# A change to a kernel

A Trainium2 kernel in raw Bass. Each change is traced through the code before it is run; then its result is given, and at the end why.

## The inputs

From the reference program:

~~~python
kernel_name = 'mk_conv_seq_d2_conv_nchw256_258f44'
~~~

The reference program's inputs, by name, type and shape:

~~~text
x: float32 [4, 256, 64, 64]
L0_conv_theta_w: float32 [128, 256]
L0_conv_theta_b: float32 [128]
L0_conv_phi_w: float32 [128, 256]
L0_conv_phi_b: float32 [128]
L0_conv_g_w: float32 [128, 256]
L0_conv_g_b: float32 [128]
L0_conv_w_w: float32 [256, 128]
L0_conv_w_b: float32 [256]
L0_conv_gamma: float32 [256]
L0_conv_beta: float32 [256]
L1_conv_theta_w: float32 [32, 256]
L1_conv_theta_b: float32 [32]
L1_conv_phi_w: float32 [32, 256]
L1_conv_phi_b: float32 [32]
L1_conv_g_w: float32 [128, 256]
L1_conv_g_b: float32 [128]
L1_conv_out_w: float32 [256, 128]
L1_conv_out_b: float32 [256]
L1_conv_gamma: float32 [1]
~~~

## The kernel

This version passes the check below. Parts that the changes do not touch are left out, as marked.

~~~python
from contextlib import ExitStack
import concourse.bass as bass
from concourse import mybir
F32 = mybir.dt.float32
F32R = mybir.dt.float32r
ALU = mybir.AluOpType
ACT = mybir.ActivationFunctionType
AX = mybir.AxisListType
P = 128
B, C, HW = 4, 256, 4096
W_IMG = 64
KT = C // P
CH = 512
NC = HW // CH
NP = B * NC
TL = CH // P
J = HW // 4
JC = J // P
D = C // 8
DV = C // 2
W1 = 2 * D + DV
PCH = CH // 4
NS = NP * TL
LEAD = 11
AHEAD = 2 * TL
LAG = 2
BN_EPS = 1e-5
EXP_LN_SET = 6
XRING = 8
XTR = 4
XSR = LEAD + 2
GPRING = 4
# ... lines 33 to 35 left out
O_E = O_HL + 1024
O_T1 = O_E + KT * C2
O_VT = O_T1 + C
O_VE = O_VT + C
O_A = O_VE + C2
O_GB = O_A + KT * C
O_Q = O_GB + P
O_R = O_Q + KT * C2
O_JUNK = O_R + C2
O_CST = O_JUNK + KT * C
O_T32, O_GWO = 12288, 14336
O_WP = O_CST
O_WG = O_WP + C
O_WTB = O_WG + C
O_WWT = O_WTB + C2
O_WW = O_WWT + C
O_EW = O_WW + C
O_WO = O_EW + KT * (C + W1)
O_BGB = O_WO + C
O_END = O_BGB + P
O_V, O_SU, O_SW = 0, B * C2, B * C2 + C + W1
EW = C + W1
XG = C + DV
W_XH, W_XL, W_GH, W_GL, W_TA, W_TB, W_SET = 0, KT * C, 2 * KT * C, 2 * KT * C + KT * DV, 2 * KT * XG, 2 * KT * XG + KT * P, 2 * KT * XG + 2 * KT * P
W_X = W_GH
S_M, S_Q, S_CW, S_U, S_MU, S_DEV, S_VAR, S_S, S_D, S_FB, S_BT, S_BG, S_GB, S_RT, S_AM, S_ONE, S_W = \
    0, 8, 16, 32, 40, 42, 50, 52, 54, 62, 70, 74, 78, 80, 82, 90, 91
V_WB, V_GAM, V_BETA, V_BO, V_BTP, V_BG, V_G, V_BP, V_W = 0, 2, 4, 6, 8, 9, 10, 11, 12
STAGES = 5
def nonlocal_then_attention(nc, xT_in, x, wp, wgT, wtb, wwT, ww, ew, woT, bgB, cols, eye, out):
    with ExitStack() as ctx:
        def sb(name, shape, dt=F32):
            return ctx.enter_context(nc.sbuf_tensor(name, shape, dt))
        def sem(name):
            return ctx.enter_context(nc.semaphore(name))
        with nc.sbuf_tensor("first", [P, XSR * 2 * KT * CH], F32) as first:
            pass
        with nc.sbuf_tensor("first_r", [P, XSR * 2 * KT * CH], F32R) as first_r:
            pass
        xs = sb("xs", [P, XSR, 2, KT, CH], F32R)
        xt_in = first[:, 0:XRING * KT * CH].rearrange("p (s t c) -> p s t c", s=XRING, t=TL)
# ... lines 77 to 100 left out
        ident = sb("ident", [P, P])
# ... lines 102 to 110 left out
        psum = ctx.enter_context(nc.psum_tensor("psum", [P, 8, 512], F32))
        B_E2, B_E1, B_O, B_TG, B_Y = 0, 2, 4, 5, 6
        scr_theta = nc.dram_tensor("scr_theta", [NP, 2 * D, CH], F32)
        scr_phi = nc.dram_tensor("scr_phi", [B, 2, D, J], F32)
        scr_shift = nc.dram_tensor("scr_shift", [NP, 2 * TL, P], F32)
        scr_w = nc.dram_tensor("scr_w", [2, P, W_SET], F32)
# ... lines 117 to 120 left out
        acc_done = sem("acc_done")
        dacc = sem("dacc")
# ... lines 123 to 140 left out
        w_mm = sem("w_mm")
        w_sum = sem("w_sum")
        w_hi = sem("w_hi")
        w_lo = sem("w_lo")
# ... lines 145 to 194 left out
        def mid(off, n):
            return first[:, off:off + n]
        def cst(off, n):
            return first[:, off:off + n]
        def kk(ap):
            return ap.rearrange("p (k n) -> p k n", k=KT)
        wgT_s, ww_s, ew_s = kk(cst(O_WG, C)), kk(cst(O_WW, C)), kk(cst(O_EW, KT * EW))
# ... lines 202 to 205 left out
        su_s, sw_s = ef[:, O_SU:O_SU + EW], kk(ef[:, O_SW:O_SW + C])
        def v_s(b):
            return ef[:, O_V + C2 * b:O_V + C2 * b + C + 1]
        def acc(b):
            return mid(O_ACC + 1024 * (b % 2), 1024).rearrange("p (t c) -> p t c", t=TL)
        dacc_s = mid(O_DACC, 1024).rearrange("p (t c) -> p t c", t=TL)
        def s1_s(b):
            return mid(O_S1 + 512 * (b % 2), 512)
        def hl_s(b):
            return mid(O_HL + 512 * (b % 2), 512)
        def t32(b):
            return mid(O_T32 + KT * EW * (b % 2), KT * EW)
        def xT(n):
            return xT_half[n % XTR // 2][:, n % 2]
        def smc(off, n=1, parts=P):
            return sm[0:parts, off:off + n]
        def wmid(b, off, n):
            if b < 2:
                return wset[:, b, off:off + n]
            return ptf[:, (b - 2) * W_SET + off:(b - 2) * W_SET + off + n]
        const_loads = ((ident[:], eye), (vc[:], cols), (cst(O_WP, C), wp), (wtb_s, wtb), (cst(O_WG, C), wgT), (cst(O_BGB, P), bgB),
                       (cst(O_WWT, C), wwT), (cst(O_WW, C), ww), (cst(O_EW, KT * EW), ew), (cst(O_WO, C), woT))
        N_CONST = len(const_loads)
        POOL_CHUNKS = (0, 1, 3, 4, 6, 7)
        DVE_CHUNKS = (2, 5)
        def parts(p):
            if p < LEAD and p % 2 == 1:
                return oh[0:D], ol[0:D], oh[D:2 * D, 0:PCH], ol[D:2 * D, 0:PCH]
            return tph[0:D], tpl[0:D], phh[D:2 * D], phl[D:2 * D]
        def wait_saved(engine, p):
            if p >= 0:
                engine.wait_ge(tp_saved[p % 2], 64 * (p // 2 + 1))
        def last_with_parts(p):
            return p - 2 if p < LEAD else p - 1
        def theta_bank(p):
            return B_TG if p >= LEAD else B_O + p % 2
        def g_bank(p):
            return B_TG if p >= LEAD else B_Y
        def turned_g(p):
            return psum[:, B_TG if p >= NC else B_Y + 1, 0:P]
        def turned_shift(m):
            return psum[0:2 * TL, B_TG if m >= 1 else B_Y + 1, 0:P]
        def energy_banks(e):
            o = B_E2 if e < AHEAD - 1 and e % 2 == 1 else B_E1
            return psum[:, o:o + 2]
        block = ctx.enter_context(nc.Block())
        @block.sync
        def _(sp):
            for n in range(NP):
                b, c = divmod(n, NC)
                if n >= XRING:
                    m = n - XRING
                    sp.wait_ge(tr_lo, m + 1)
                    if c in POOL_CHUNKS:
                        sp.wait_ge(acc_done, NC * (m // NC) + c + 1)
                    else:
                        sp.wait_ge(dacc, m // NC + 1)
                sp.dma_start(xt_in[:, n % XRING], xT_v[b, c]).then_inc(xin[n % XRING], 16)
                if n >= 2 and n - 2 < N_CONST:
                    sp.dma_start(*const_loads[n - 2]).then_inc(consts, 16)
            def load_x(p):
                b, c = divmod(p, NC)
                if p >= 2:
                    sp.wait_ge(xs_lo, p - 1)
                sp.dma_start(xstage[:, p % 2], x_v[b, :, :, c * CH:(c + 1) * CH]).then_inc(xst[p % 2], 16)
            def save_tp(p):
                b, c = divmod(p, NC)
                th_h, th_l, ph_h, ph_l = parts(p)
                sp.wait_ge(th_lo, p + 1)
                sp.dma_start(scr_theta[p, 0:D], th_h.bitcast(F32)).then_inc(tp_saved[p % 2], 16)
                sp.dma_start(scr_theta[p, D:2 * D], th_l.bitcast(F32)).then_inc(tp_saved[p % 2], 16)
                sp.wait_ge(phi_lo, p + 1)
                sp.dma_start(scr_phi[b, 0, :, c * PCH:(c + 1) * PCH], ph_h.bitcast(F32)).then_inc(tp_saved[p % 2], 16)
                sp.dma_start(scr_phi[b, 1, :, c * PCH:(c + 1) * PCH], ph_l.bitcast(F32)).then_inc(tp_saved[p % 2], 16)
            def load_theta(m):
                if m >= TH4:
                    sp.wait_ge(e2_mm, TL * (m - TH4 + 1))
                wait_saved(sp, m)
                sp.dma_start(theta4[0:2 * D, m % TH4].bitcast(F32), scr_theta[m]).then_inc(th4[m % TH4], 16)
                sp.dma_start(theta4[2 * D:3 * D, m % TH4].bitcast(F32), scr_theta[m, 0:D]).then_inc(th4[m % TH4], 16)
            def load_phi(b):
                wait_saved(sp, NC * (b + 1) - 2)
                wait_saved(sp, NC * (b + 1) - 1)
                if b >= 2:
                    sp.wait_ge(e2_mm, TL * NC * (b - 1))
                for q in range(3):
                    sp.dma_start(phi4[D * q:D * (q + 1), b % 2].bitcast(F32), scr_phi[b, q // 2]).then_inc(ph4, 16)
            def row_shift(m):
                sp.wait_ge(sh_ev, m + 1)
                sp.dma_start(scr_shift[m], shiftT[:]).then_inc(sh_saved, 16)
                sp.wait_ge(sh_saved, 16 * (m + 1))
                sp.dma_start(theta4[3 * D:3 * D + 2, m % TH4].bitcast(F32),
                             scr_shift[m].rearrange("(h r) n -> h (r n)", h=2)).then_inc(sh_row[m % TH4], 16)
            load_x(0)
            load_x(1)
            for p in range(LEAD):
                load_x(p + 2)
                if p >= 1:
                    save_tp(p - 1)
                if p == NC + 1:
                    load_phi(0)
                    for m in range(3):
                        load_theta(m)
                if p == LEAD - 1:
                    sp.wait_ge(w_lo, B)
                    sp.dma_start(scr_w.rearrange("a p n -> p a n"),
                                 ptf[:, 0:2 * W_SET].bitcast(F32).rearrange("p (a n) -> p a n", a=2)).then_inc(w_saved, 16)
            save_tp(LEAD - 1)
            row_shift(0)
            for t in range(NP + 2):
                p = t + LEAD
                if t >= 2:
                    b, c = divmod(t - 2, NC)
                    sp.wait_ge(y_ev, KT * (t - 1))
# ... lines 320 to 340 left out
        def _(pool):
            nc.gpsimd.memset(smc(S_ONE), 1.0 / HW).then_inc(ones_set, 1)
            pool.wait_ge(ones_set, 1)
            nc.gpsimd.memset(phi4[3 * D:3 * D + 2].bitcast(F32), 1.0).then_inc(one_rows, 1)
            pool.wait_ge(one_rows, 1)
            for n in range(NP):
                b, c = divmod(n, NC)
                if c == 1:
                    pool.wait_ge(xin[(n - 1) % XRING], 16 * ((n - 1) // XRING + 1))
                    pool.wait_ge(xin[n % XRING], 16 * (n // XRING + 1))
                    if b >= 2:
                        pool.wait_ge(tsum, b - 1)
                    nc.gpsimd.tensor_tensor(acc(b), xt_in[:, (n - 1) % XRING], xt_in[:, n % XRING], ALU.add).then_inc(acc_done, 2)
                elif c in POOL_CHUNKS and c > 1:
                    pool.wait_ge(xin[n % XRING], 16 * (n // XRING + 1))
                    pool.wait_ge(acc_done, NC * b + (2 if c == 3 else c if c != 6 else 5))
                    nc.gpsimd.tensor_tensor(acc(b), acc(b), xt_in[:, n % XRING], ALU.add).then_inc(acc_done, 2 if c - 1 in DVE_CHUNKS else 1)
            def split_hi(p):
                pool.wait_ge(xst[p % 2], 16 * (p // 2 + 1))
                if p >= XSR:
                    pool.wait_ge(xp_mm, KT * (p - XSR + 1))
                nc.gpsimd.tensor_scalar(xs[:, p % XSR, 0], xstage[:, p % 2], 1.0, 1.0, ALU.mult, ALU.mult).then_inc(xs_hi, 1)
            def split_lo(p):
                pool.wait_ge(xs_hi, p + 1)
                pool.wait_ge(xs_lo, p)
                nc.gpsimd.tensor_tensor(xs[:, p % XSR, 1], xstage[:, p % 2], xs[:, p % XSR, 0], ALU.subtract).then_inc(xs_lo, 1)
            def theta_hi(p):
                pool.wait_ge(th_sum, p + 1)
                wait_saved(pool, last_with_parts(p))
                nc.gpsimd.tensor_scalar(parts(p)[0], tp[0:D], 1.0, 1.0, ALU.mult, ALU.mult).then_inc(th_hi, 1)
            def theta_lo(p):
                pool.wait_ge(th_hi, p + 1)
                nc.gpsimd.tensor_tensor(parts(p)[1], tp[0:D], parts(p)[0], ALU.subtract).then_inc(th_lo, 1)
            def split_phi(p):
                pool.wait_ge(phi_pool, p + 1)
                wait_saved(pool, last_with_parts(p))
                if p >= 1:
                    pool.wait_ge(g_bias, p)
                nc.gpsimd.tensor_scalar(parts(p)[2], phip[D:2 * D], 1.0, 1.0, ALU.mult, ALU.mult).then_inc(phi_hi, 1)
                pool.wait_ge(phi_hi, p + 1)
                nc.gpsimd.tensor_tensor(parts(p)[3], phip[D:2 * D], parts(p)[2], ALU.subtract).then_inc(phi_lo, 1)
                pool.wait_ge(phi_lo, p + 1)
            def bias_g(p):
                pool.wait_ge(g_raw, p + 1)
                if p >= GPRING:
                    pool.wait_ge(gt_mm, p - GPRING + 1)
                b = p // NC
                nc.gpsimd.tensor_scalar(gpool[:, p % GPRING], graw[:], smc(S_BG + b), 0.0, ALU.add, ALU.add).then_inc(g_bias, 1)
            def probs_hi(s):
                pool.wait_ge(ex2, s + 1)
                if s >= 2:
                    pool.wait_ge(pv_mm, s - 1)
                if s == 0:
                    pool.wait_ge(w_saved, 16)
                nc.gpsimd.tensor_scalar(pT[:, s % 2, 0], expT[:, s % 2], 1.0, 1.0, ALU.mult, ALU.mult).then_inc(pt_hi, 1)
            for p in range(LEAD):
                theta_lo(p)
# ... lines 398 to 415 left out
        def _(act):
            def gram_out(b):
                act.wait_ge(gram_mm, NC * (b + 1))
                if b >= 2:
                    act.wait_ge(mid_ev, STAGES * (b - 2) + 1)
                for m in range(KT):
                    ins = nc.scalar.activation(kk(hl_s(b))[:, m], psum[:, 4 + 2 * (b % 2) + m, 256:512], ACT.Copy, scale=1.0 / HW)
                ins.then_inc(gram_hl, 1)
            for n in range(NP):
                act.wait_ge(xin[n % XRING], 16 * (n // XRING + 1))
                if n >= XTR:
                    act.wait_ge(gram_mm, n - XTR + 1)
                nc.scalar.copy(xT(n)[:, :, 0], xt_in[:, n % XRING]).then_inc(tr_hi, 1)
                if n % NC == 1 and n > NC:
                    gram_out(n // NC - 1)
            gram_out(B - 1)
            def split_hi(p):
                act.wait_ge(xst[p % 2], 16 * (p // 2 + 1))
                if p < 2:
                    act.wait_ge(gram_mm, NP)
                if p == 6:
                    act.wait_ge(w_lo, B)
                    act.wait_ge(wo_done, 1)
                nc.scalar.copy(xs[:, p % XSR, 0], xstage[:, p % 2]).then_inc(xs_hi, 1)
            def theta_hi(p):
                act.wait_ge(th_sum, p + 1)
                wait_saved(act, last_with_parts(p))
                nc.scalar.copy(parts(p)[0], tp[0:D]).then_inc(th_hi, 1)
            def y_out(t, m):
                b = t // NC
                act.wait_ge(y_mm, KT * t + m + 1)
                if m == 0 and t >= 1:
                    act.wait_ge(stored, 16 * t)
                nc.scalar.activation(ostage[:, m], psum[:, B_Y + m], ACT.Identity,
                                     bias=smc(S_FB + 2 * b + m)).then_inc(y_ev, 1)
            def theta_out(p):
                b = p // NC
                act.wait_ge(th_mm, p + 1)
                if p >= 1:
                    act.wait_ge(th_lo, p)
                    act.wait_ge(phi_pool, p)
                else:
                    act.wait_ge(bias_ev, 1)
                nc.scalar.activation(tp[:], psum[0:2 * D, theta_bank(p)], ACT.Identity,
                                     bias=smc(S_BT + b, 1, 2 * D)).then_inc(th_sum if p < LEAD else th_half, 1)
            def turned_g_hi(p):
                act.wait_ge(gt_mm, p + 1)
                nc.scalar.copy(gT[:, 0, 0, p], turned_g(p)).then_inc(gt_hi, 1)
            def weight_hi(b):
                act.wait_ge(w_sum, b + 1)
                nc.scalar.copy(kk(wmid(b, W_TA, KT * P))[:, :, 0:2 * D], kk(t32(b))[:, :, XG:EW])
                nc.scalar.copy(kk(wmid(b, W_GH, KT * DV)), kk(t32(b))[:, :, C:XG])
                nc.scalar.copy(kk(wmid(b, W_XH, KT * C)), kk(t32(b))[:, :, 0:C]).then_inc(w_hi, 1)
            def exponent1(e):
                m, r = divmod(e, TL)
                act.wait_ge(mx, e + 1)
                if r == 0 and m >= 2:
                    act.wait_ge(ln_done, m - 1)
                nc.scalar.activation(energy_banks(e), energy_banks(e), ACT.Exp, bias=nmax[:, m % 2, r:r + 1],
                                     accum_out=den[:, m % 2, r:r + 1]).then_inc(ex1, 1)
                if r == TL - 1:
                    act.wait_ge(ex1, e + 1)
                    if m >= 1:
                        act.wait_ge(sh_all, m)
                    nc.scalar.activation(lnden[:], den[:, m % 2], ACT.Ln).then_inc(ln_done, 1)
            def exponent2(s):
                act.wait_ge(e2_mm, s + 1)
                if s >= 2:
                    act.wait_ge(pt_lo, s - 1)
                nc.scalar.activation(expT[:, s % 2], psum[:, B_E2:B_E2 + 2], ACT.Exp).then_inc(ex2, 1)
            def attn_hi(t):
                act.wait_ge(pv_mm, TL * (t + 1))
                if t >= 1:
                    act.wait_ge(y_mm, KT * t)
                else:
                    wait_saved(act, LEAD - 2)
                nc.scalar.copy(oh[:], psum[:, B_O]).then_inc(o_hi, 1)
            act.wait_ge(variance, 1)
            nc.scalar.activation(smc(S_RT, 2), smc(S_VAR, 2), ACT.Sqrt).then_inc(root, 1)
            nc.scalar.add_instruction(mybir.InstLoadActFuncSet(name=nc.get_next_instruction_name(), act_func_set_id=EXP_LN_SET))
            split_hi(0)
            weight_hi(0)
            split_hi(1)
            for p in range(LEAD):
                theta_out(p)
                theta_hi(p)
                if p + 2 < LEAD:
                    split_hi(p + 2)
                if 2 <= p <= NC + 1:
                    turned_g_hi(p - 2)
                if 1 <= p < B:
                    weight_hi(p)
            for e in range(AHEAD - 1):
                exponent1(e)
            for s in range(NS + LAG + 4):
                t, q = divmod(s, TL)
                p = t + LEAD
                if s < NS:
                    exponent2(s)
                if s + AHEAD - 1 < NS:
                    exponent1(s + AHEAD - 1)
# ... lines 517 to 525 left out
        def _(pe):
            def split_product(o, wh, wl, vh, vl, start, stop):
                nc.tensor.matmul(o, wh, vh, start=start, stop=False)
                nc.tensor.matmul(o, wl, vh, start=False, stop=False)
                return nc.tensor.matmul(o, wh, vl, start=False, stop=stop)
            def gram(n):
                b, c = divmod(n, NC)
                pe.wait_ge(tr_lo, n + 1)
                if c == 0 and b >= 2:
                    pe.wait_ge(gram_ev, b - 1)
                for t in range(TL):
                    hl = xT(n)[:, t].rearrange("p h c -> p (h c)")
                    for m in range(KT):
                        ins = nc.tensor.matmul(psum[:, 4 + 2 * (b % 2) + m, m * P:2 * C], hl[:, m * P:(m + 1) * P],
                                               hl[:, m * P:2 * C], start=(c == 0 and t == 0), stop=(c == NC - 1 and t == TL - 1))
                ins.then_inc(gram_mm, 1)
# ... lines 542 to 583 left out
            def theta_phi_product():
                pe.wait_ge(consts, 16 * N_CONST)
                for m in range(KT):
                    nc.tensor.matmul(psum[:, m, 0:C + 1], wp_s[:, m * P:(m + 1) * P], wtb_s, start=True, stop=True)
                nc.tensor.matmul(psum[0:1, 2, 0:C + 1], vc[:, V_BP:V_BP + 1], wtb_s, start=True, stop=True).then_inc(q_mm, 1)
            for n in range(NP):
                gram(n)
# ... lines 591 to 598 left out
            for m in range(KT):
                nc.tensor.transpose(psum[:, B_E1, m * P:(m + 1) * P], sw_s[:, m], ident[:])
            for m in range(KT):
                ins = nc.tensor.matmul(psum[:, B_E1, C:EW], sw_s[:, m], ew_s[:, m, C:EW], start=(m == 0), stop=(m == KT - 1))
            ins.then_inc(su_mm, 1)
            def bias_product():
                pe.wait_ge(d_ready, 1)
                d_v = smc(S_D, 2 * B).rearrange("p (b m) -> p b m", m=2)
                for m in range(KT):
                    nc.tensor.matmul(psum[0:2 * D, B_Y, 0:B], ew_s[:, m, XG:EW], d_v[:, :, m], start=(m == 0), stop=(m == KT - 1))
                for m in range(KT):
                    ins = nc.tensor.matmul(psum[:, B_Y, B:2 * B], ew_s[:, m, C:XG], d_v[:, :, m], start=(m == 0), stop=(m == KT - 1))
                ins.then_inc(bias_mm, 1)
            def weight_product(b):
                if b == 0:
                    pe.wait_ge(su_ev, 1)
                else:
                    pe.wait_ge(w_sum, b)
                for m in range(KT):
                    ins = nc.tensor.matmul(psum[:, B_E1 + m, 0:EW], v_s(b)[:, m * P:(m + 1) * P], su_s, start=True, stop=True)
                ins.then_inc(w_mm, 1)
            def project_theta(p, shifts=0):
                b = p // NC
                pe.wait_ge(xs_lo, p + 1)
                if p % NC == 0:
                    if b < 2:
                        pe.wait_ge(w_lo, b + 1)
                    else:
                        pe.wait_ge(wp_back, 16 * (b - 1))
                if p >= LEAD:
                    pe.wait_ge(sh_ev, shifts)
                elif p >= 2:
                    pe.wait_ge(th_sum, p - 1)
                o, w, x = psum[:, theta_bank(p)], wset[:, b % 2], xs[:, p % XSR]
                for k in range(KT):
                    if p < LEAD:
                        ta = w[:, W_TA + k * P:W_TA + (k + 1) * P]
                        ins = split_product(o[0:2 * D], ta[:, 0:2 * D], ta[:, 2 * D:4 * D], x[:, 0, k], x[:, 1, k], k == 0, k == KT - 1)
                        continue
                    nc.tensor.matmul(o, w[:, W_TA + k * P:W_TA + (k + 1) * P], x[:, 0, k], start=(k == 0), stop=False)
                    ins = nc.tensor.matmul(o, w[:, W_TB + k * P:W_TB + (k + 1) * P], x[:, 1, k], start=False, stop=(k == KT - 1))
                ins.then_inc(th_mm, 1)
            def project_g(p):
                b = p // NC
                if p >= LEAD:
                    pe.wait_ge(th_sum, p + 1)
                elif p >= 1:
                    pe.wait_ge(g_raw, p)
                else:
                    pe.wait_ge(bias_ev, 1)
                o, w, x = psum[:, g_bank(p)], wset[:, b % 2], xs[:, p % XSR]
                for k in range(KT):
                    ins = split_product(o, w[:, W_GH + k * DV:W_GH + (k + 1) * DV], w[:, W_GL + k * DV:W_GL + (k + 1) * DV],
                                        x[:, 0, k], x[:, 1, k], k == 0, k == KT - 1)
                ins.then_inc(g_mm, 1)
            def turn_g(p, gs, shifts):
                pe.wait_ge(g_bias, p + 1)
                if p >= 1:
                    pe.wait_ge(gt_lo, p)
                if gs > 0:
                    pe.wait_ge(g_raw, gs)
                if shifts > 0:
                    pe.wait_ge(sh_ev, shifts)
                nc.tensor.transpose(turned_g(p), gpool[:, p % GPRING], ident[:]).then_inc(gt_mm, 1)
            def turn_shift(m, turned, gs):
                pe.wait_ge(sh_two, m + 1)
                pe.wait_ge(gt_lo, turned)
                if gs > 0:
                    pe.wait_ge(g_raw, gs)
                if m >= 1:
                    pe.wait_ge(sh_ev, m)
                nc.tensor.transpose(turned_shift(m), shift2[:].rearrange("p h r -> p (h r)"), ident[:]).then_inc(sh_mm, 1)
            def energies1(e):
                m, r = divmod(e, TL)
                b = m // NC
                if r == 0:
                    pe.wait_ge(th4[m % TH4], 32 * (m // TH4 + 1))
                    if m % NC == 0:
                        pe.wait_ge(ph4, 48 * (b + 1))
                if e >= AHEAD - 1:
                    pe.wait_ge(ex1, e)
                elif e >= 2:
                    pe.wait_ge(ex1, e - 1)
                else:
                    pe.wait_ge(w_sum, B)
                for h in range(2):
                    ins = nc.tensor.matmul(energy_banks(e)[:, h], theta4[0:3 * D, m % TH4, r * P:(r + 1) * P],
                                           phi4[0:3 * D, b % 2, h * CH:(h + 1) * CH], start=True, stop=True)
                ins.then_inc(e1_mm, 1)
            def energies2(s):
                t, q = divmod(s, TL)
                b = t // NC
                if q == 0:
                    pe.wait_ge(sh_row[t % TH4], 16 * (t // TH4 + 1))
                if s >= 1:
                    pe.wait_ge(ex2, s)
                else:
                    pe.wait_ge(one_rows, 1)
                    pe.wait_ge(ex1, AHEAD - 2)
# ... lines 698 to 712 left out
                for jj in range(2):
                    ins = split_product(psum[:, B_O], gT[:, b % 2, 0, 2 * q + jj], gT[:, b % 2, 1, 2 * q + jj],
                                        pT[:, s % 2, 0, jj], pT[:, s % 2, 1, jj],
                                        q == 0 and jj == 0, q == TL - 1 and jj == 1)
                ins.then_inc(pv_mm, 1)
            def x1_part(t, m):
                b = t // NC
                if t % NC == 0 and m == 0:
                    if b < 2:
                        pe.wait_ge(w_lo, b + 1)
                    else:
                        pe.wait_ge(wx_back, 16 * (b - 1))
                if t >= 1:
                    pe.wait_ge(y_ev, KT * (t - 1) + m + 1)
                w, x = wset[:, b % 2], xs[:, t % XSR]
                for k in range(KT):
                    cols = slice(k * C + m * P, k * C + (m + 1) * P)
                    ins = split_product(psum[:, B_Y + m], w[:, W_XH:W_XL][:, cols], w[:, W_XL:W_GH][:, cols],
                                        x[:, 0, k], x[:, 1, k], k == 0, False)
                ins.then_inc(xp_mm, 1)
            def convolve(t, m):
                pe.wait_ge(o_lo, t + 1)
                if t == 0 and m == 0:
                    pe.wait_ge(wo_done, 1)
                split_product(psum[:, B_Y + m], woh[:, m * P:(m + 1) * P], wol[:, m * P:(m + 1) * P], oh[:], ol[:],
                              False, True).then_inc(y_mm, 1)
            weight_product(0)
            bias_product()
            for p in range(LEAD):
                project_theta(p)
                project_g(p)
                if 2 <= p <= NC + 1:
                    turn_g(p - 2, 0, 0)
                if 1 <= p < B:
                    weight_product(p)
            for e in range(AHEAD):
                energies1(e)
                if e == TL + 2:
                    turn_shift(0, NC, 0)
            for s in range(NS + LAG + 3):
                t, q = divmod(s, TL)
                p = t + LEAD
                if s < NS:
                    energies2(s)
# ... lines 757 to 775 left out
        def _(dve):
            tt, ts, stt, cp = nc.vector.tensor_tensor, nc.vector.tensor_scalar, nc.vector.scalar_tensor_tensor, nc.vector.tensor_copy
            steps = [0]
            def then(ins):
                steps[0] += 1
                ins.then_inc(chain, 1)
                dve.wait_ge(chain, steps[0])
            def gram_sum(b):
                dve.wait_ge(gram_hl, b + 1)
                s1, hl, o = kk(s1_s(b)), kk(hl_s(b)), psum[:, 4 + 2 * (b % 2):6 + 2 * (b % 2)]
                stt(s1[:, 0], o[:, 0, 0:C], 1.0 / HW, hl[:, 0], ALU.mult, ALU.add)
                stt(s1[:, 1, P:C], o[:, 1, P:C], 1.0 / HW, hl[:, 1, P:C], ALU.mult, ALU.add)
                cp(s1[:, 1, 0:P], hl[:, 1, 0:P]).then_inc(gram_ev, 1)
            def pixel_sum(b):
                dve.wait_ge(acc_done, NC * (b + 1))
                dve.wait_ge(dacc, b + 1)
                then(tt(acc(b), acc(b), dacc_s, ALU.add))
                if b >= 1:
                    dve.wait_ge(mid_mm, STAGES * (b - 1) + 1)
                nc.vector.tensor_reduce(tsum_s, acc(b).rearrange("p t c -> p c t"), AX.X, ALU.add).then_inc(tsum, 1)
            def image_result(b, stage):
                i = STAGES * b + stage
                o, o2 = psum[:, 2 * (i % 2)], psum[:, 2 * (i % 2) + 1]
                dve.wait_ge(mid_mm, i + 1)
                if stage == 0:
                    cp(e_s[:, :, C], o[:, 0:2])
                    cp(smc(S_M + 2 * b, 2), o[:, 0:2])
                    ins = tt(e_s[:, :, 0:C], kk(o2), kk(s1_s(b)), ALU.add)
                elif stage == 1:
                    for m in range(KT):
                        stt(t1_s[:, m], bgB_s, smc(S_M + 2 * b + m), o[:, m * P:(m + 1) * P], ALU.mult, ALU.add)
                    ins = tt(gb_s, o2[0:1, 0:P], bgB_s[0:1], ALU.add)
                elif stage == 2:
                    cp(mid(O_VT, C), o2[:, 0:C])
                    ins = cp(v_s(b), o[:, 0:C + 1])
                elif stage == 3:
                    cp(ve_s[:, 0:C + 1], o[:, 0:C + 1])
                    cp(ve_s[:, C + 1:C + 2], v_s(b)[:, C:C + 1])
                    ins = cp(mid(O_A, KT * C), o2)
                else:
                    for m, bank in ((0, o), (1, o2)):
                        col = S_CW + 4 * b + 2 * m
                        cp(smc(col), bank[:, C:C + 1])
                        ts(smc(col + 1), bank[:, C + 1:C + 2], vc[:, V_WB + m:V_WB + m + 1], None, ALU.add)
                        ins = nc.vector.tensor_tensor_reduce(out=mid(O_JUNK + m * C, C), in0=bank[:, 0:C], in1=a_s[:, m], scale=1.0,
                                                             scalar=0.0, op0=ALU.mult, op1=ALU.add, accum_out=smc(S_Q + 2 * b + m))
                ins.then_inc(mid_ev, 1)
            for n in range(NP):
                b, c = divmod(n, NC)
                dve.wait_ge(tr_hi, n + 1)
                tt(xT(n)[:, :, 1], xt_in[:, n % XRING], xT(n)[:, :, 0], ALU.subtract).then_inc(tr_lo, 1)
                if n == NC:
                    dve.wait_ge(q_mm, 1)
                    cp(q_s[:, :, 0:C + 1], psum[:, 0:2, 0:C + 1])
                    cp(r_s, psum[0:1, 2, 0:C + 1]).then_inc(q_ev, 1)
                if b >= 2 and c == 0:
                    image_result(b - 2, STAGES - 1)
                if b >= 1 and c == 1:
                    gram_sum(b - 1)
                    pixel_sum(b - 1)
                if b >= 1 and 4 <= c < STAGES + 3:
                    image_result(b - 1, c - 4)
                if c == DVE_CHUNKS[1]:
                    m = n - DVE_CHUNKS[1] + DVE_CHUNKS[0]
                    tt(dacc_s, xt_in[:, m % XRING], xt_in[:, n % XRING], ALU.add).then_inc(dacc, 1)
            image_result(B - 2, STAGES - 1)
            pixel_sum(B - 1)
            gram_sum(B - 1)
            for stage in range(STAGES):
                image_result(B - 1, stage)
            def per_image(off, m):
                return sm[:, off:off + 2 * B].rearrange("p (b m) -> p b m", m=2)[:, :, m]
            def all_images(off):
                return smc(off, 2 * B).rearrange("p (b m) -> p b m", m=2)
            cw = smc(S_CW, 4 * B).rearrange("p (b m j) -> p b m j", m=2, j=2)
            dve.wait_ge(mid_ev, STAGES * B)
            tt(all_images(S_U), cw[:, :, :, 0], cw[:, :, :, 1], ALU.add)
            then(tt(all_images(S_AM), cw[:, :, :, 0], cw[:, :, :, 0], ALU.mult))
            nc.vector.tensor_reduce(smc(S_MU, 2), smc(S_U, 8).rearrange("p (b m) -> p m b", m=2), AX.X, ALU.add)
# ... lines 855 to 861 left out
            then(nc.vector.tensor_reduce(smc(S_VAR, 2), smc(S_DEV, 8).rearrange("p (b m) -> p m b", m=2), AX.X, ALU.add))
            ts(smc(S_VAR, 2), smc(S_VAR, 2), 1.0 / B, BN_EPS, ALU.mult, ALU.add).then_inc(variance, 1)
            dve.wait_ge(root, 1)
            v, r, h = smc(S_VAR, 2), smc(S_S, 2), smc(S_DEV, 2)
# ... lines 866 to 874 left out
            for m in range(KT):
                ins = ts(per_image(S_D, m), cw[:, :, m, 1], smc(S_MU + m), smc(S_S + m), ALU.subtract, ALU.mult)
            then(ins)
            for m in range(KT):
                ins = ts(per_image(S_D, m), per_image(S_D, m), vc[:, V_BETA + m:V_BETA + m + 1], None, ALU.add)
            ins.then_inc(d_ready, 1)
            dve.wait_ge(d_ready, 1)
            then(ts(smc(S_GB, 2), vc[:, V_BO:V_BO + 2], vc[:, V_G:V_G + 1], None, ALU.mult))
            for m in range(KT):
                ts(per_image(S_FB, m), per_image(S_D, m), smc(S_GB + m), None, ALU.add)
            dve.wait_ge(su_mm, 1)
            cp(su_s, psum[:, B_E1, 0:EW]).then_inc(su_ev, 1)
            def weight_sum(b):
                dve.wait_ge(w_mm, b + 1)
                tt(t32(b).rearrange("p (k n) -> p k n", k=KT), psum[:, B_E1:B_E1 + 2, 0:EW], ew_s, ALU.add).then_inc(w_sum, 1)
            def weight_lo(b):
                dve.wait_ge(w_hi, b + 1)
                ta, tb = kk(wmid(b, W_TA, KT * P)), kk(wmid(b, W_TB, KT * P))
                ts(tb[:, :, 0:2 * D], kk(ident[:]), 0.0, None, ALU.mult)
                cp(tb[:, :, 2 * D:4 * D], kk(t32(b))[:, :, XG:EW])
                tt(ta[:, :, 2 * D:4 * D], kk(t32(b))[:, :, XG:EW], ta[:, :, 0:2 * D], ALU.subtract)
                tt(kk(wmid(b, W_GL, KT * DV)), kk(t32(b))[:, :, C:XG], kk(wmid(b, W_GH, KT * DV)), ALU.subtract)
                tt(kk(wmid(b, W_XL, KT * C)), kk(t32(b))[:, :, 0:C], kk(wmid(b, W_XH, KT * C)), ALU.subtract).then_inc(w_lo, 1)
            def split_x(p):
                dve.wait_ge(xs_hi, p + 1)
                tt(xs[:, p % XSR, 1], xstage[:, p % 2], xs[:, p % XSR, 0], ALU.subtract).then_inc(xs_lo, 1)
            split_x(0)
            weight_sum(0)
            weight_lo(0)
            dve.wait_ge(bias_mm, 1)
            ts(smc(S_BT, B, 2 * D), psum[0:2 * D, B_Y, 0:B], vc[0:2 * D, V_BTP:V_BTP + 1], None, ALU.add)
            ts(smc(S_BG, B), psum[:, B_Y, B:2 * B], vc[:, V_BG:V_BG + 1], None, ALU.add).then_inc(bias_ev, 1)
            then(ts(mid(O_GWO, C), wo_s, vc[:, V_G:V_G + 1], None, ALU.mult))
            then(cp(woh[:], mid(O_GWO, C)))
            tt(wol[:], mid(O_GWO, C), woh[:], ALU.subtract).then_inc(wo_done, 1)
            def theta_sum(p):
                dve.wait_ge(th_half, p - LEAD + 1)
                tt(tp[:], psum[2 * D:4 * D, theta_bank(p)], tp[:], ALU.add).then_inc(th_sum, 1)
            def phi_out(p):
                dve.wait_ge(th_sum, p + 1)
# ... lines 915 to 923 left out
                dve.wait_ge(phi_pool, p + 1)
                cp(phh[D:2 * D], phip[D:2 * D]).then_inc(phi_hi, 1)
                dve.wait_ge(phi_hi, p + 1)
                tt(phl[D:2 * D], phip[D:2 * D], phh[D:2 * D], ALU.subtract).then_inc(phi_lo, 1)
            def pool_g(p):
                dve.wait_ge(g_mm, p + 1)
                if p >= 1:
                    dve.wait_ge(g_bias, p)
                nc.vector.tensor_reduce(graw[:].rearrange("p (r c) -> p r c", c=W_IMG // 2),
                                        psum[:, g_bank(p)].rearrange("p (r i c j) -> p r c i j", i=2, j=2, c=W_IMG // 2),
                                        AX.XY, ALU.max).then_inc(g_raw, 1)
            def split_g(p):
                b, c = divmod(p, NC)
                dve.wait_ge(gt_mm, p + 1)
                if b >= 2:
                    dve.wait_ge(pv_mm, TL * NC * (b - 1))
                if p >= NC:
                    cp(gT[:, b % 2, 0, c], turned_g(p)).then_inc(gt_hi, 1)
                dve.wait_ge(gt_hi, p + 1)
                tt(gT[:, b % 2, 1, c], turned_g(p), gT[:, b % 2, 0, c], ALU.subtract).then_inc(gt_lo, 1)
            def row_max(e):
                m, r = divmod(e, TL)
                dve.wait_ge(e1_mm, e + 1)
                if m >= 2 and r == 0:
                    dve.wait_ge(ex1, TL * (m - 1))
                    dve.wait_ge(sh_all, m - 1)
                nc.vector.tensor_reduce(nmax[:, m % 2, r:r + 1], energy_banks(e), AX.XY, ALU.max, negate=True).then_inc(mx, 1)
            def make_shift(m):
                dve.wait_ge(ln_done, m + 1)
                tt(shift[:], nmax[:, m % 2], lnden[:], ALU.subtract).then_inc(sh_all, 1)
                dve.wait_ge(sh_all, m + 1)
                cp(shift_r[:], shift[:]).then_inc(sh_hi, 1)
                dve.wait_ge(sh_hi, m + 1)
                if m >= 1:
                    dve.wait_ge(sh_mm, m)
                cp(shift2[:, 0], shift_r[:])
                tt(shift2[:, 1], shift[:], shift_r[:], ALU.subtract).then_inc(sh_two, 1)
            def shift_out(m):
                dve.wait_ge(sh_mm, m + 1)
                if m >= 1:
                    dve.wait_ge(sh_saved, 16 * m)
                cp(shiftT[:], turned_shift(m)).then_inc(sh_ev, 1)
            def probs_lo(s):
                dve.wait_ge(pt_hi, s + 1)
                tt(pT[:, s % 2, 1], expT[:, s % 2], pT[:, s % 2, 0], ALU.subtract).then_inc(pt_lo, 1)
            def attn_lo(t):
                dve.wait_ge(o_hi, t + 1)
                tt(ol[:], psum[:, B_O], oh[:], ALU.subtract).then_inc(o_lo, 1)
            for p in range(LEAD):
                if p + 1 < LEAD:
                    split_x(p + 1)
                phi_out(p)
                pool_g(p)
                if 2 <= p <= NC + 1:
                    split_g(p - 2)
                if 1 <= p < B:
                    weight_sum(p)
                if 1 <= p < B:
                    weight_lo(p)
            for e in range(AHEAD - 1):
                row_max(e)
                if e == TL + 1:
                    make_shift(0)
            shift_out(0)
            for s in range(NS + LAG + 2):
                t, q = divmod(s, TL)
                p = t + LEAD
                if s + AHEAD - 1 < NS:
# ... lines 992 to 1008 left out
def kernel(**inputs):
# ... lines 1010 to 1012 left out
    def a(name):
        return np.asarray(inputs[name])
    def tiles(w):
        return np.ascontiguousarray(w.reshape(KT, P, -1).transpose(1, 0, 2).reshape(P, -1))
    def col(v):
        return tiles(v.reshape(-1, 1)) if v.size == C else v.reshape(-1, 1)
# ... lines 1019 to 1042 left out
    args = [nc.dram_tensor("in_" + n, v.shape, mybir.dt.from_np(v.dtype), kind="ExternalInput").ap() for n, v in arrays.items()]
    out = nc.dram_tensor("out_y", (B, C, HW), F32, kind="ExternalOutput").ap()
# ... lines 1045 to 1048 left out
~~~

## The check

Each version is built for the chip and then run in the instruction-level simulator with its race detector on. The run must end, and the outputs must be finite and agree with the reference within bounds. A version can fail by a data race, a semaphore race, a deadlock, NaN or inf, wrong values, a read of memory that it has not written, or a refusal by the build. The simulator fills memory that was never written with NaN and refuses most reads of bytes that still belong to an earlier tile.

## Change 1, to the kernel above

~~~diff
--- before.py
+++ after.py
@@ -237,6 +237,10 @@
                 engine.wait_ge(tp_saved[p % 2], 64 * (p // 2 + 1))
         def last_with_parts(p):
             return p - 2 if p < LEAD else p - 1
+        def half_columns(half):
+            return slice(C, EW) if half == 0 else slice(0, C)
+        def weights_beside(p):
+            return [(0, 1)] if p == 0 else [(p, 0), (p, 1)] if p < B else []
         def theta_bank(p):
             return B_TG if p >= LEAD else B_O + p % 2
         def g_bank(p):
@@ -307,7 +311,7 @@
                     for m in range(3):
                         load_theta(m)
                 if p == LEAD - 1:
-                    sp.wait_ge(w_lo, B)
+                    sp.wait_ge(w_lo, 2 * B)
                     sp.dma_start(scr_w.rearrange("a p n -> p a n"),
                                  ptf[:, 0:2 * W_SET].bitcast(F32).rearrange("p (a n) -> p a n", a=2)).then_inc(w_saved, 16)
             save_tp(LEAD - 1)
@@ -353,8 +357,12 @@
                     nc.gpsimd.tensor_tensor(acc(b), xt_in[:, (n - 1) % XRING], xt_in[:, n % XRING], ALU.add).then_inc(acc_done, 2)
                 elif c in POOL_CHUNKS and c > 1:
                     pool.wait_ge(xin[n % XRING], 16 * (n // XRING + 1))
-                    pool.wait_ge(acc_done, NC * b + (2 if c == 3 else c if c != 6 else 5))
-                    nc.gpsimd.tensor_tensor(acc(b), acc(b), xt_in[:, n % XRING], ALU.add).then_inc(acc_done, 2 if c - 1 in DVE_CHUNKS else 1)
+                    pool.wait_ge(acc_done, NC * b + (2 if c == 3 else c))
+                    nc.gpsimd.tensor_tensor(acc(b), acc(b), xt_in[:, n % XRING], ALU.add).then_inc(acc_done, 2 if c == 3 else 1)
+                elif c == DVE_CHUNKS[1]:
+                    pool.wait_ge(dacc, b + 1)
+                    pool.wait_ge(acc_done, NC * b + c)
+                    nc.gpsimd.tensor_tensor(acc(b), acc(b), dacc_s, ALU.add).then_inc(acc_done, 1)
             def split_hi(p):
                 pool.wait_ge(xst[p % 2], 16 * (p // 2 + 1))
                 if p >= XSR:
@@ -434,7 +442,7 @@
                 if p < 2:
                     act.wait_ge(gram_mm, NP)
                 if p == 6:
-                    act.wait_ge(w_lo, B)
+                    act.wait_ge(w_lo, 2 * B)
                     act.wait_ge(wo_done, 1)
                 nc.scalar.copy(xs[:, p % XSR, 0], xstage[:, p % 2]).then_inc(xs_hi, 1)
             def theta_hi(p):
@@ -461,11 +469,13 @@
             def turned_g_hi(p):
                 act.wait_ge(gt_mm, p + 1)
                 nc.scalar.copy(gT[:, 0, 0, p], turned_g(p)).then_inc(gt_hi, 1)
-            def weight_hi(b):
-                act.wait_ge(w_sum, b + 1)
-                nc.scalar.copy(kk(wmid(b, W_TA, KT * P))[:, :, 0:2 * D], kk(t32(b))[:, :, XG:EW])
-                nc.scalar.copy(kk(wmid(b, W_GH, KT * DV)), kk(t32(b))[:, :, C:XG])
-                nc.scalar.copy(kk(wmid(b, W_XH, KT * C)), kk(t32(b))[:, :, 0:C]).then_inc(w_hi, 1)
+            def weight_hi(b, half):
+                act.wait_ge(w_sum, 2 * b + half + 1)
+                if half == 0:
+                    nc.scalar.copy(kk(wmid(b, W_TA, KT * P))[:, :, 0:2 * D], kk(t32(b))[:, :, XG:EW])
+                    nc.scalar.copy(kk(wmid(b, W_GH, KT * DV)), kk(t32(b))[:, :, C:XG]).then_inc(w_hi, 1)
+                else:
+                    nc.scalar.copy(kk(wmid(b, W_XH, KT * C)), kk(t32(b))[:, :, 0:C]).then_inc(w_hi, 1)
             def exponent1(e):
                 m, r = divmod(e, TL)
                 act.wait_ge(mx, e + 1)
@@ -494,7 +504,7 @@
             nc.scalar.activation(smc(S_RT, 2), smc(S_VAR, 2), ACT.Sqrt).then_inc(root, 1)
             nc.scalar.add_instruction(mybir.InstLoadActFuncSet(name=nc.get_next_instruction_name(), act_func_set_id=EXP_LN_SET))
             split_hi(0)
-            weight_hi(0)
+            weight_hi(0, 0)
             split_hi(1)
             for p in range(LEAD):
                 theta_out(p)
@@ -503,8 +513,8 @@
                     split_hi(p + 2)
                 if 2 <= p <= NC + 1:
                     turned_g_hi(p - 2)
-                if 1 <= p < B:
-                    weight_hi(p)
+                for b, half in weights_beside(p):
+                    weight_hi(b, half)
             for e in range(AHEAD - 1):
                 exponent1(e)
             for s in range(NS + LAG + 4):
@@ -609,20 +619,21 @@
                 for m in range(KT):
                     ins = nc.tensor.matmul(psum[:, B_Y, B:2 * B], ew_s[:, m, C:XG], d_v[:, :, m], start=(m == 0), stop=(m == KT - 1))
                 ins.then_inc(bias_mm, 1)
-            def weight_product(b):
-                if b == 0:
+            def weight_product(b, half):
+                if b == 0 and half == 0:
                     pe.wait_ge(su_ev, 1)
-                else:
-                    pe.wait_ge(w_sum, b)
+                elif b > 0:
+                    pe.wait_ge(w_sum, 2 * b + half - 1)
+                cols = half_columns(half)
                 for m in range(KT):
-                    ins = nc.tensor.matmul(psum[:, B_E1 + m, 0:EW], v_s(b)[:, m * P:(m + 1) * P], su_s, start=True, stop=True)
+                    ins = nc.tensor.matmul(psum[:, B_E1 + m, cols], v_s(b)[:, m * P:(m + 1) * P], su_s[:, cols], start=True, stop=True)
                 ins.then_inc(w_mm, 1)
             def project_theta(p, shifts=0):
                 b = p // NC
                 pe.wait_ge(xs_lo, p + 1)
                 if p % NC == 0:
                     if b < 2:
-                        pe.wait_ge(w_lo, b + 1)
+                        pe.wait_ge(w_lo, 2 * b + 1)
                     else:
                         pe.wait_ge(wp_back, 16 * (b - 1))
                 if p >= LEAD:
@@ -680,7 +691,7 @@
                 elif e >= 2:
                     pe.wait_ge(ex1, e - 1)
                 else:
-                    pe.wait_ge(w_sum, B)
+                    pe.wait_ge(w_sum, 2 * B)
                 for h in range(2):
                     ins = nc.tensor.matmul(energy_banks(e)[:, h], theta4[0:3 * D, m % TH4, r * P:(r + 1) * P],
                                            phi4[0:3 * D, b % 2, h * CH:(h + 1) * CH], start=True, stop=True)
@@ -719,7 +730,7 @@
                 b = t // NC
                 if t % NC == 0 and m == 0:
                     if b < 2:
-                        pe.wait_ge(w_lo, b + 1)
+                        pe.wait_ge(w_lo, 2 * b + 2)
                     else:
                         pe.wait_ge(wx_back, 16 * (b - 1))
                 if t >= 1:
@@ -736,15 +747,15 @@
                     pe.wait_ge(wo_done, 1)
                 split_product(psum[:, B_Y + m], woh[:, m * P:(m + 1) * P], wol[:, m * P:(m + 1) * P], oh[:], ol[:],
                               False, True).then_inc(y_mm, 1)
-            weight_product(0)
+            weight_product(0, 0)
             bias_product()
             for p in range(LEAD):
                 project_theta(p)
                 project_g(p)
                 if 2 <= p <= NC + 1:
                     turn_g(p - 2, 0, 0)
-                if 1 <= p < B:
-                    weight_product(p)
+                for b, half in weights_beside(p):
+                    weight_product(b, half)
             for e in range(AHEAD):
                 energies1(e)
                 if e == TL + 2:
@@ -788,8 +799,6 @@
                 cp(s1[:, 1, 0:P], hl[:, 1, 0:P]).then_inc(gram_ev, 1)
             def pixel_sum(b):
                 dve.wait_ge(acc_done, NC * (b + 1))
-                dve.wait_ge(dacc, b + 1)
-                then(tt(acc(b), acc(b), dacc_s, ALU.add))
                 if b >= 1:
                     dve.wait_ge(mid_mm, STAGES * (b - 1) + 1)
                 nc.vector.tensor_reduce(tsum_s, acc(b).rearrange("p t c -> p c t"), AX.X, ALU.add).then_inc(tsum, 1)
@@ -837,6 +846,8 @@
                     image_result(b - 1, c - 4)
                 if c == DVE_CHUNKS[1]:
                     m = n - DVE_CHUNKS[1] + DVE_CHUNKS[0]
+                    if b >= 1:
+                        dve.wait_ge(acc_done, NC * (b - 1) + DVE_CHUNKS[1] + 1)
                     tt(dacc_s, xt_in[:, m % XRING], xt_in[:, n % XRING], ALU.add).then_inc(dacc, 1)
             image_result(B - 2, STAGES - 1)
             pixel_sum(B - 1)
@@ -884,23 +895,26 @@
                 ts(per_image(S_FB, m), per_image(S_D, m), smc(S_GB + m), None, ALU.add)
             dve.wait_ge(su_mm, 1)
             cp(su_s, psum[:, B_E1, 0:EW]).then_inc(su_ev, 1)
-            def weight_sum(b):
-                dve.wait_ge(w_mm, b + 1)
-                tt(t32(b).rearrange("p (k n) -> p k n", k=KT), psum[:, B_E1:B_E1 + 2, 0:EW], ew_s, ALU.add).then_inc(w_sum, 1)
-            def weight_lo(b):
-                dve.wait_ge(w_hi, b + 1)
-                ta, tb = kk(wmid(b, W_TA, KT * P)), kk(wmid(b, W_TB, KT * P))
-                ts(tb[:, :, 0:2 * D], kk(ident[:]), 0.0, None, ALU.mult)
-                cp(tb[:, :, 2 * D:4 * D], kk(t32(b))[:, :, XG:EW])
-                tt(ta[:, :, 2 * D:4 * D], kk(t32(b))[:, :, XG:EW], ta[:, :, 0:2 * D], ALU.subtract)
-                tt(kk(wmid(b, W_GL, KT * DV)), kk(t32(b))[:, :, C:XG], kk(wmid(b, W_GH, KT * DV)), ALU.subtract)
-                tt(kk(wmid(b, W_XL, KT * C)), kk(t32(b))[:, :, 0:C], kk(wmid(b, W_XH, KT * C)), ALU.subtract).then_inc(w_lo, 1)
+            def weight_sum(b, half):
+                dve.wait_ge(w_mm, 2 * b + half + 1)
+                cols = half_columns(half)
+                tt(kk(t32(b))[:, :, cols], psum[:, B_E1:B_E1 + 2, cols], ew_s[:, :, cols], ALU.add).then_inc(w_sum, 1)
+            def weight_lo(b, half):
+                dve.wait_ge(w_hi, 2 * b + half + 1)
+                if half == 0:
+                    ta, tb = kk(wmid(b, W_TA, KT * P)), kk(wmid(b, W_TB, KT * P))
+                    ts(tb[:, :, 0:2 * D], kk(ident[:]), 0.0, None, ALU.mult)
+                    cp(tb[:, :, 2 * D:4 * D], kk(t32(b))[:, :, XG:EW])
+                    tt(ta[:, :, 2 * D:4 * D], kk(t32(b))[:, :, XG:EW], ta[:, :, 0:2 * D], ALU.subtract)
+                    tt(kk(wmid(b, W_GL, KT * DV)), kk(t32(b))[:, :, C:XG], kk(wmid(b, W_GH, KT * DV)), ALU.subtract).then_inc(w_lo, 1)
+                else:
+                    tt(kk(wmid(b, W_XL, KT * C)), kk(t32(b))[:, :, 0:C], kk(wmid(b, W_XH, KT * C)), ALU.subtract).then_inc(w_lo, 1)
             def split_x(p):
                 dve.wait_ge(xs_hi, p + 1)
                 tt(xs[:, p % XSR, 1], xstage[:, p % 2], xs[:, p % XSR, 0], ALU.subtract).then_inc(xs_lo, 1)
             split_x(0)
-            weight_sum(0)
-            weight_lo(0)
+            weight_sum(0, 0)
+            weight_lo(0, 0)
             dve.wait_ge(bias_mm, 1)
             ts(smc(S_BT, B, 2 * D), psum[0:2 * D, B_Y, 0:B], vc[0:2 * D, V_BTP:V_BTP + 1], None, ALU.add)
             ts(smc(S_BG, B), psum[:, B_Y, B:2 * B], vc[:, V_BG:V_BG + 1], None, ALU.add).then_inc(bias_ev, 1)
@@ -976,10 +990,10 @@
                 pool_g(p)
                 if 2 <= p <= NC + 1:
                     split_g(p - 2)
-                if 1 <= p < B:
-                    weight_sum(p)
-                if 1 <= p < B:
-                    weight_lo(p)
+                for b, half in weights_beside(p):
+                    weight_sum(b, half)
+                for b, half in weights_beside(p):
+                    weight_lo(b, half)
             for e in range(AHEAD - 1):
                 row_max(e)
                 if e == TL + 1:
~~~

### Trace

1. The hunks, in order.
 - `half_columns`: half 0 is columns C:EW, half 1 is 0:C. `weights_beside(0)` is [(0,1)], and for p = 1..3 it is both halves.
 - SP waits `w_lo` at 2*B.
 - Pool: `acc_done` counts change, and a new Pool add of `dacc_s` into `acc(b)` at c = 5.
 - ACT: the wait in `split_hi(6)` becomes 2*B; `weight_hi` is split, with `w_hi` per half.
 - PE: `weight_product(b, half)` writes half of banks B_E1+m, which are 2 and 3; `w_lo`/`w_sum` waits are rescaled in `project_theta`, `energies1` and `x1_part`; calls move.
 - DVE: `pixel_sum` loses its add; the `dacc_s` write gains an `acc_done` wait; `weight_sum`/`weight_lo` are split; calls move.

2. Pool counts, image 0. c=1 adds 2, giving 2. c=3 waits 2 and adds 2, giving 4. c=4 waits 4, giving 5. c=5 waits `dacc` >= 1 and `acc_done` >= 5, giving 6. c=6 waits 6, giving 7. c=7 waits 7, giving 8. Image 3 has the same steps plus 24 and ends at 32. The SP ring reuse waits `NC * (m // NC) + c + 1`: for c = 0, 3, 4, 6, 7 these are 1, 4, 5, 7, 8, each reached only after the add that reads that slot. Chunks 2 and 5 are covered by `dacc`. The counts agree.

3. Can `dacc_s` be overwritten while Pool reads it? At n = 13, DVE waits `acc_done` >= 8*0 + 5 + 1 = 6, the increment of Pool's add at c=5 of image 0. At n = 29 it waits 22, the count after image 2's c=5. Pool's read waits `dacc` >= b+1. Each side waits on the other's earlier trip, so there is no cycle. `pixel_sum(b)` waits `acc_done` 8(b+1), and the Pool adds are chained by completion counts. The operands are SBUF fp32, legal for GpSimd. The removed `dacc` wait is covered transitively by Pool's.

4. Weight counts. The order of halves is (0,0), (0,1), (1,0), (1,1), ... on PE, DVE and ACT, so the half's 1-based index is 2b+half+1. `weight_sum` waits that on `w_mm`, `weight_hi` on `w_sum`, `weight_lo` on `w_hi`. `project_theta(8)` waits `w_lo` >= 3, half (1,0), which holds W_TA, W_TB, W_GH and W_GL. `x1_part` waits 2b+2, which holds W_XH and W_XL. All three totals at the end are 8 = 2*B. These match.

5. Does the moved half (0,1) cause a hang? PE issues product (0,1) after `project_g(0)`. DVE reaches `weight_sum(0,1)` after `pool_g(0)`, and `weight_lo(0,1)` waits `w_hi` 2. ACT gives it after `theta_out(0)`, `theta_hi(0)` and `split_hi(2)`. The x load for p = 2 needs `xs_lo` 1, already given by `split_x(0)`. `split_hi(6)` is issued at p = 4, after the p = 3 halves. No cycle appears among the printed lines; `phi_out` is partly left out.

6. t32 reuse: `weight_sum(2,0)` overwrites t32(0). Its ACT reads ended before `w_hi` 2, which DVE waited on in `weight_lo(0,1)`. DVE's own read by that `weight_lo` is far earlier on its queue, with waited work between. The shapes hold: `ew_s[:, :, cols]`, the PSUM slice and t32 are each [128, 2, 192] or [128, 2, 256]. The matmul outputs are 192 or 256 columns, inside one bank.

7. Now the PSUM banks. EW = 256 + 64 + 128 = 448, so both halves of an output sit in the same 2 KiB bank: columns 0:256 and 256:448 of bank 2, likewise of bank 3. First trip: is product (0,1), which has no wait, clear of `weight_sum(0,0)` reading banks 2 and 3? `project_theta(0)` before it on PE waits `w_lo` >= 1. That increment follows `w_hi` 1, which follows `w_sum` 1, the completion of that read. This one is ordered.

8. Is product (1,0) clear of `weight_sum(0,1)`? The wait is `pe.wait_ge(w_sum, 2 * b + half - 1)` = 1, met since step 7. The other PE waits at p = 1 are `xs_lo` >= 2, from `split_x(1)`, and `g_raw` >= 1, from `pool_g(0)`. Both come before `weight_sum(0,1)` on DVE. Nothing makes PE wait for `w_sum` 2. So product (1,0) writes columns 256:448 of banks 2 and 3, on all partitions, while DVE may be reading columns 0:256 of those banks.

9. Does the separation of columns save it? The Trainium skill's PSUM page says that a TensorE write and a VectorE read in one bank and 32-partition quadrant at once collide even at disjoint columns, and that guarding must be by bank and quadrant, not address. All four quadrants are shared here. Columns do not help.

10. The next pair is worse. Product (1,1) waits `w_sum` >= 2, a value given by `weight_sum(0,1)`. `weight_sum(1,0)` waits `w_mm` >= 3, the completion of product (1,0). Once `w_mm` is 3, PE goes straight on to product (1,1) into banks 2 and 3, columns 0:256. DVE, if free, starts reading columns 256:448 of the same banks at the same time. No semaphore links that read (`w_sum` 3) to product (1,1). The same recurs for b = 2 and 3: waits 3 and 4, then 5 and 6, are each one half short of the preceding read. The original waited `w_sum` >= b, which covered every earlier read.

11. Do the values go wrong as well? Each product matmul is a single start/stop with no accumulation, so a start=True clearing the bank's bits harms no sum. The columns read are not overwritten. The damage is the unordered same-bank access itself, not a stale column.

12. Weighing: the Pool rearrangement, counts, buffer reuse and shapes close. Steps 8 and 10 leave TensorE writes and VectorE reads on banks 2 and 3 with nothing to order them, from image 1 onward, on every schedule unordered and in step 10 likely overlapping in time. The forecast is a PSUM bank conflict reported as a data race, first at product (1,0) or (1,1) against `weight_sum`.

Verdict before the run: it fails with a data race (chance of passing: 6 in 100).

### Result

The version failed with a data race.

~~~text
PsumBankConflict: PSUM bank conflict (core 0): DVE READ(psum) and the earlier PE WRITE(psum) both use PSUM bank 2, partitions 0-31, and nothing orders them: the earlier instruction is PE instruction #404 and engine DVE is only synchronized with PE instructions through #391.
Prior Instruction I-3458 :  PE Matmult wait:S[w_sum]>=1 out=[dt.float32@psum_set+1280:[[4096, 128], [1, 192]]] in=[dt.float32@ef_set+1296:[[2048, 128], [1, 192]], dt.float32@ef_set+260:[[2048, 128], [1, 128]]] start_tensor_calc=True stop_tensor_calc=True tile_size=(128, 128) tile_position=(0, 0) 
Current Instruction I-6925 : DVE TensorTensor wait:S[w_mm]>=2 out=[dt.float32@first_set+12288:[[26624, 128], [448, 2], [1, 256]]] in=[dt.float32@psum_set+1024:[[4096, 128], [512, 2], [1, 256]], dt.float32@first_set+22172:[[26624, 128], [448, 2], [1, 256]]] op=AluOpType.add  update:S[w_sum]++1
~~~

## Trying a fix

Step 8 found it. The prior Matmult, PE #404 with `w_sum` >= 1 and output psum+1280, is product (1,0). The current TensorTensor, with `w_mm` >= 2 from psum+1024, is `weight_sum(0,1)`. One corrected threshold mends this pair and step 10's pairs.

~~~diff
--- before.py
+++ after.py
@@ -624,5 +624,5 @@
                     pe.wait_ge(su_ev, 1)
                 elif b > 0:
-                    pe.wait_ge(w_sum, 2 * b + half - 1)
+                    pe.wait_ge(w_sum, 2 * b + half)
                 cols = half_columns(half)
                 for m in range(KT):
~~~

Every product of images 1 to 3 now waits for all 2b+half earlier sums; product (0,1) stays ordered by `w_lo` >= 1. The new risk is deadlock, but sum (p,0) needs only product (p,0), and sum (0,1) needs product (0,1), already issued at p = 0. The halves stay split. Reuse of `t32` and the Pool counts look sound. The remaining risk is a left-out line or a second fault hidden behind this one. Chance of passing: 90 in 100.

The patched version passed the check.

The run confirms that the patched version has neither this bank conflict nor a deadlock; it was not run on a chip. The threshold `2 * b + half` counts exactly the sums issued before each product, so the patch cures the fault without surplus order. It gives up any overlap between a product and the preceding half's read, which the shared banks rule out. The split into halves and the Pool's new add stay.

## Why change 1 failed

The deciding rule is in the Trainium skill's PSUM page: TensorE writes and VectorE reads must be ordered per bank and quadrant, and disjoint columns do not help. Before the change, whole outputs were written after `pe.wait_ge(w_sum, b)`, which covered every earlier read.

A chip would be harmed where the accesses overlap: the same page reports `PSUM_COLLISION`, status 1004 and wrong data for colliding reads. Whether they overlap in time here was not measured.

The trace in hindsight. Step 8 decided it, with step 9 supplying the bank rule. One clause is false: step 3 says that each side waits on the other's earlier trip, but Pool's wait on `dacc` >= b + 1 is for DVE's write of the same image. Only DVE's wait on `acc_done` reaches back to image b - 1, which is enough for step 3's conclusion that these two waits form no cycle.

The result settles step 12's "(1,0) or (1,1)" as (1,0). The further pairs of step 10 follow from the code but were not reported. The patched version passes with the Pool rearrangement and the half counts of steps 2 to 6 unchanged, so those closings hold in the simulator. Step 5 rested partly on `phi_out`, which is partly left out.

To carry over. When a PSUM output is cut into column pieces with their own semaphore counts, check that each TensorE write is ordered, directly or through other waits, against every other engine's access to any piece in the same bank and 32-partition quadrant, not only against the reads of its own columns.
